# A change to a kernel

A Trainium2 kernel in raw Bass. Each change is traced through the code before it is run; then its result is given, and at the end why.

## The inputs

From the reference program:

~~~python
kernel_name = 'mk_flamingo_gated_d1_seqx_r8_8a0301'
~~~

The reference program's inputs, by name, type and shape:

~~~text
x: float32 [128, 64, 128]
ctx_1024: float32 [128, 64, 128]
g_xattn: float32 [1]
g_ffn: float32 [1]
L0_xattn_W_q: float32 [128, 128]
L0_xattn_b_q: float32 [128]
L0_xattn_W_k: float32 [128, 128]
L0_xattn_b_k: float32 [128]
L0_xattn_W_v: float32 [128, 128]
L0_xattn_b_v: float32 [128]
L0_xattn_W_o: float32 [128, 128]
L0_xattn_b_o: float32 [128]
L0_ffn_w_red: float32 [128, 16]
L0_ffn_wg: float32 [8, 16]
L0_ffn_W1: float32 [8, 128, 256]
L0_ffn_b1: float32 [8, 256]
L0_ffn_W2: float32 [8, 256, 128]
L0_ffn_b2: float32 [8, 128]
~~~

## The kernel

This version passes the check below. Parts that the changes do not touch are left out, as marked.

~~~python
from contextlib import ExitStack
import concourse.bass as bass
from concourse import mybir
ALU = mybir.AluOpType
ACT = mybir.ActivationFunctionType
F32 = mybir.dt.float32
BF16 = mybir.dt.bfloat16
U32 = mybir.dt.uint32
I32 = mybir.dt.int32
AX_X = mybir.AxisListType.X
P = 128
D = 128
H = 16
DK = D // H
S = 64
B = 128
N = B * S
CU = 4
CT = CU * P
NC = N // CT
NU = N // P
RT = 4
HI = H // RT
EPS = 1e-5
ISC = float(DK) ** -0.5
# ... lines 26 to 31 left out
NX = NE + 1
DX = D + NX
R_MEAN, R_RSTD, R_GATE, R_ID = DX - 1, DX, DX + 1, DX + 2
ROWS = N + P
NB = 16
LAG1, LAG2, LAGV, LAGO = 4, 10, 11, 12
# ... lines 38 to 42 left out
SLOTS = NU + LAGO
# ... lines 44 to 50 left out
def gated_block(nc, x, ctx_in, g_xattn, g_ffn, W_q, b_q, W_k, b_k, W_v, b_v, W_o, b_o, w_red, wg, W1, b1, W2, b2, out):
    es = ExitStack()
    with es:
        def sb(name, shape, dt=F32):
            return es.enter_context(nc.sbuf_tensor(name, shape, dt))
        def pb(name, shape, dt=F32):
            return es.enter_context(nc.psum_tensor(name, shape, dt))
        def sem(name):
            return es.enter_context(nc.semaphore(name))
        x_t = x.rearrange("(t two) s d -> (two s) t d", two=2)
        c_t = ctx_in.rearrange("(t two) s d -> (two s) t d", two=2)
        out_rows = out.rearrange("b s d -> (b s) d")
        records = nc.dram_tensor("records", [NE * ROWS + P, RW], F32, kind="Internal").ap()
        b2_parts = nc.dram_tensor("b2_parts", [3, NE * D], BF16, kind="Internal").ap()
        ident = sb("ident", [P, P])
        wq, wk = sb("wq", [P, D]), sb("wk", [P, D])
        wv = sb("wv", [P, 2, S])
        wqp, wkp = sb("wqp", [P, D]), sb("wkp", [P, D])
        brow, browp = sb("brow", [1, 2, D]), sb("browp", [1, 2, D])
        one, warm = sb("one", [1, 1]), sb("warm", [1, 1])
        b16 = sb("b16", [P, 2])
        bvc, bvb = sb("bvc", [P, 1]), sb("bvb", [P, D])
        bo, tgbo = sb("bo", [P, D]), sb("tgbo", [P, D])
        gx, tg, gf, tgf = (sb(n, [P, 1]) for n in ("gx", "tg", "gf", "tgf"))
# ... lines 75 to 81 stand in the diff
        par, bkp, upar = sb("par", [P, 2]), sb("bkp", [P, 2]), sb("upar", [P, CU, 2])
        mhalf = sb("mhalf", [P, CU])
        wred, wredT = sb("wred", [P, GD]), sb("wredT", [GD, P])
        wgs, wgn, wg2 = (sb(n, [NE, GD]) for n in ("wgs", "wgn", "wg2"))
        wgT = sb("wgT", [GD, NE])
        nrm = sb("nrm", [NE, 4])
        wmean = sb("wmean", [GD, 2])
        wc = sb("wc", [P, 32])
        w1 = sb("w1", [P, NE, HID])
        w2 = sb("w2", [P, NE, HH, D])
        w1l = sb("w1l", [P, NE, HID])
        bw = sb("bw", [P, 8])
        bhl = sb("bhl", [P, 3, 8], BF16)
        br = sb("br", [P, 2, 8])
        b2s = sb("b2s", [P, NE, D], BF16)
        pick = sb("pick", [P, P], BF16)
        tri, ones = sb("tri", [P, P], BF16), sb("ones", [P, P], BF16)
        XR = sb("XR", [P, NU, RW])
# ... lines 100 to 103 left out
        ve, rstd = sb("ve", [P, CU]), sb("rstd", [P, CU])
        std = [sb(f"std{i}", [P, CU]) for i in range(3)]
        gsq = [sb(f"gsq{i}", [P, CU]) for i in range(2)]
        gve, dev2, bmean = sb("gve", [P, CU]), sb("dev2", [P, D]), sb("bmean", [P, 2])
        xn = sb("xn", [P, CU, D])
        xT = [sb(f"xT{i}", [P, CT]) for i in range(2)]
        cT, xwT = sb("cT", [P, CT]), sb("xwT", [P, P])
        Qf = sb("Qf", [P, CT])
        qb = [sb(f"qb{i}", [P, CT], BF16) for i in range(2)]
        kb = sb("kb", [P, CT], BF16)
        kT = [sb(f"kT{i}", [P, CU, 2, 2, S]) for i in range(3)]
        Kd = [sb(f"Kd{i}", [P, HI, CT], BF16) for i in range(2)]
        Qd = [sb(f"Qd{i}", [P, 2, CT]) for i in range(3)]
        V = [sb(f"V{i}", [P, CU, H, 32]) for i in range(3)]
        mx = [sb(f"mx{i}", [P, RT, P // RT]) for i in range(2)]
# ... lines 119 to 125 stand in the diff
        oh = sb("oh", [P, NU, NE], BF16)
        pos = sb("pos", [P, NU], U32)
        gn = max(b - a for a, b in GROUPS)
        ex, ey, ky = (sb(n, [P, gn, NE]) for n in ("ex", "ey", "ky"))
        col = sb("col", [P, 6, gn])
        blank = sb("blank", [P, RW])
        eid, row = sb("eid", [P, NT], I32), sb("row", [P, NT], I32)
        tile_i, tile_no = sb("tile_i", [P, T1], I32), sb("tile_no", [P, T1])
        cmpt = sb("cmpt", [P, T1, NE])
        rowf, rsum = sb("rowf", [P, T1]), sb("rsum", [P, T1])
        tl = sb("tl", [P, 10, NE])
        ti = sb("ti", [P, 2, NE], I32)
        edge = sb("edge", [P, NE + 1])
        bpos = sb("bpos", [P, NE], I32)
        rr = [sb(f"rr{i}", [P, RW]) for i in range(NB)]
        fo = [sb(f"fo{i}", [P, D]) for i in range(NB)]
        fx = [sb(f"fx{i}", [P, D]) for i in range(2)]
        fxT = [sb(f"fxT{i}", [P, P]) for i in range(2)]
        w1s = [sb(f"w1s{i}", [P, HID]) for i in range(2)]
        fgT = [sb(f"fgT{i}", [P, HH, P]) for i in range(2)]
        sc = pb("sc", [P, RT, 512])
        pv = pb("pv", [P, 512])
        m0, m1, m2 = (pb(n, [P, 512]) for n in ("m0", "m1", "m2"))
        x_in = [sem(f"x_in{i}") for i in range(3)]
        c_in = [sem(f"c_in{i}") for i in range(2)]
        qk_in, w_in = sem("qk_in"), sem("w_in")
# ... lines 152 to 158 stand in the diff
        bhl_ok = sem("bhl_ok")
        chain = sem("chain")
        st_ok, mv_ok, ve_ok, rstd_ok, xn_ok, xb_ok = (
            sem(n) for n in ("st_ok", "mv_ok", "ve_ok", "rstd_ok", "xn_ok", "xb_ok"))
        xT_ps, cT_ps, xT_sb, cT_sb = (sem(n) for n in ("xT_ps", "cT_ps", "xT_sb", "cT_sb"))
        q_ps, k_ps, v_ps = (sem(n) for n in ("q_ps", "k_ps", "v_ps"))
        qb_ok, qf_ok, kb_ok, kT_ok, v_ok = (sem(n) for n in ("qb_ok", "qf_ok", "kb_ok", "kT_ok", "v_ok"))
        kd_in = [sem(f"kd_in{i}") for i in range(2)]
        qd_in = [sem(f"qd_in{i}") for i in range(3)]
# ... lines 168 to 174 stand in the diff
            sem(n) for n in ("wt_ps", "wt_ok", "woc_ps", "wox_ok", "std_ok", "peak_ok", "lead_ok"))
        diff_ok, ex_ok, oh_ok, cnt_ps, cnt_rd, pos_ok, gate_ok = (
            sem(n) for n in ("diff_ok", "ex_ok", "oh_ok", "cnt_ps", "cnt_rd", "pos_ok", "gate_ok"))
        rec_out, rec_late, fill_out, blank_out = (sem(n) for n in ("rec_out", "rec_late", "fill_out", "blank_out"))
        eid_ok, row_ok, bpos_ok = sem("eid_ok"), sem("row_ok"), sem("bpos_ok")
        r_in = [sem(f"r_in{i}") for i in range(NB)]
        scat = [sem(f"scat{i}") for i in range(NB)]
# ... lines 182 to 189 stand in the diff
            u = n % CU
            return slice(P * u + S * b, P * u + S * b + S)
        peak_at, lead_at, pick_at, count_at, place_at, gate_at = (
            {route_slots(g)[i]: g for g in range(LAST)} for i in range(6))
        gate_done_at = {k + (g < LAST - 1): g for k, g in gate_at.items()}
        sends = {8: (0, 4), 9: (3, 1), 10: (3, 1), 11: (3, 1), 12: (3, 1), 13: (3, 1), 14: (3, 1), 15: (8, 0), 16: (4, 4),
                 17: (4, 4), 18: (1, 7)}
        last_count = m0[:, 2 * P:2 * P + (GROUPS[LAST][1] - GROUPS[LAST][0] + 1) * NE]
        def first_of_four(i):
            return (i if i < T1 else i - T1) % 4 == 0
        def four(i):
            return range(i, min(i + 4, T1 if i < T1 else NT))
        block = es.enter_context(nc.Block())
        @block.sync
        def _(sp):
# ... lines 205 to 211 left out
            for p in range(2):
                sp.dma_start(wv[:, p, :].rearrange("k (h d) -> k h d", d=DK),
                             W_v.rearrange("k (h p d) -> p k h d", p=2, d=DK)[p]).then_inc(w_in, 16)
            sp.dma_start(wox[:, 0:D], W_o).then_inc(w_in, 16)
            sp.dma_start(gx[:, :], g_xattn.rearrange("(o n) -> o n", o=1).to_broadcast([P, 1])).then_inc(w_in, 16)
            sp.dma_start(gf[:, :], g_ffn.rearrange("(o n) -> o n", o=1).to_broadcast([P, 1])).then_inc(w_in, 16)
            sp.dma_start(bvc[:, :], b_v.rearrange("(n o) -> n o", o=1)).then_inc(w_in, 16)
            sp.dma_start(bo[:, :], b_o.rearrange("(o n) -> o n", o=1).to_broadcast([P, D])).then_inc(w_in, 16)
# ... lines 220 to 224 left out
            def weights(s):
                for e in range(2 * s - 2, 2 * s):
                    if 1 <= s < 5:
                        sp.dma_start(w1[:, e], W1[e]).then_inc(w1_in, 16)
                        sp.dma_start(w1l[:, e], W1[e, D - 1:D, :].to_broadcast([P, HID])).then_inc(w1_in, 16)
# ... lines 230 to 251 left out
            for s in range(NC):
# ... lines 253 to 259 left out
                for i in range(HI):
                    sp.dma_start(Kd[s % 2][i::HI, i, :], kb[i::HI, :]).then_inc(kd_in[s % 2], 16)
# ... lines 262 to 266 left out
                for i in range(HI):
                    sp.dma_start(Qd[s % 3][i::HI, i // 2, :], Qf[i::HI, :]).then_inc(qd_in[s % 3], 16)
# ... lines 269 to 272 left out
            def record(i):
# ... lines 274 to 276 left out
                if first_of_four(i):
                    row_of.update(zip(four(i), nc.values_load_multi_w_load_instructions(
                        row[0:1, four(i).start:four(i).stop], (mybir.EngineType.SP,), min_val=0, max_val=NE * ROWS,
                        skip_runtime_bounds_check_because="a count of rows, cut at the blank block's first")[1]))
# ... lines 281 to 293 left out
            sp.wait_ge(rec_late, 16 * (NU - EARLY))
# ... lines 295 to 300 left out
        def _(pool):
# ... lines 302 to 307 left out
            def deviation(c):
# ... lines 309 to 317 left out
                nc.gpsimd.tensor_tensor(std[c % 3][:, :], ve[:, :], rstd[:, :], ALU.mult).then_inc(std_ok, 1)
            def with_bias(c):
# ... lines 320 to 323 left out
                nc.gpsimd.tensor_tensor(X[:, CU * c:CU * c + CU, :], XC[c % 3][:, :, :],
                                        tgbo[:, :].rearrange("p (o d) -> p o d", o=1).to_broadcast([P, CU, D]),
                                        ALU.add).then_inc(xb_ok, 1)
            def norm(c):
                deviation(c)
                pool.wait_ge(xT_ps, c)
                for u in range(CU):
                    i = nc.gpsimd.tensor_scalar(xn[:, u, :], XC[c % 3][:, u, :], mv[c % 2][:, u, 0:1], rstd[:, u:u + 1],
                                                ALU.subtract, ALU.mult)
                i.then_inc(xn_ok, 1)
                with_bias(c)
            def gate_norm(c):
# ... lines 336 to 338 left out
                nc.gpsimd.tensor_scalar(gve[:, :], gsq[c % 2][:, :], 1.0 / D, EPS, ALU.mult, ALU.add).then_inc(gve_ok, 1)
# ... lines 340 to 345 left out
            def send(first, last):
                for u in range(first, last):
# ... lines 348 to 353 left out
            nc.gpsimd.memset(V[0][:, :, :, :], 0.0).then_inc(zero_p, 1)
            nc.gpsimd.memset(V[1][:, :, :, :], 0.0).then_inc(zero_p, 1)
# ... lines 356 to 359 left out
            nc.gpsimd.memset(V[2][:, :, :, :], 0.0).then_inc(zero_p, 1)
# ... lines 361 to 363 left out
            def constants():
# ... lines 365 to 374 left out
                nc.gpsimd.iota(pos[:, :].bitcast(I32), pattern=[[P, NU]], base=0, channel_multiplier=1).then_inc(pstep, 1)
# ... lines 376 to 384 left out
            def spread(c):
# ... lines 386 to 390 left out
                nc.gpsimd.tensor_tensor(MD[c % 2][:, :, :],
                                        mS[c % 2][:, :].rearrange("p (o t) -> p o t", o=1).to_broadcast([P, 2, P]),
                                        imask[:, :].rearrange("p (i o) -> p i o", o=1).to_broadcast([P, 2, P]),
                                        ALU.mult).then_inc(md_ok, 1)
# ... lines 395 to 420 left out
        def _(act):
# ... lines 422 to 428 left out
            def permuted(w, wp):
                nc.scalar.activation(wp[:, :].rearrange("p (t d i) -> p t d i", t=RT, d=DK),
                                     w[:, :].rearrange("p (t i d) -> p t d i", t=RT, d=DK), ACT.Copy).then_inc(perm_ok, 1)
            def permuted_biases():
                for i in range(2):
                    b_ = nc.scalar.activation(browp[:, i, :].rearrange("o (t d i) -> o t d i", t=RT, d=DK),
                                              brow[:, i, :].rearrange("o (t i d) -> o t d i", t=RT, d=DK), ACT.Copy)
                b_.then_inc(brow_ok, 1)
# ... lines 437 to 453 left out
            def squares(n):
                c, u = n // CU, n % CU
                act.wait_ge(x1_ok, n + 1)
# ... lines 457 to 473 left out
            def turned_weights():
                act.wait_ge(wt_ps, 1)
                nc.scalar.activation(wt[:, :, :].rearrange("p a c -> p (a c)"), pv[:, P:3 * P], ACT.Copy).then_inc(wt_ok, 1)
            def output_logits():
                act.wait_ge(woc_ps, 1)
                nc.scalar.activation(clog[:, :], pv[:, NX:2 * NX], ACT.Copy)
                nc.scalar.activation(wox[:, D:DX], pv[:, 0:NX], ACT.Copy).then_inc(wox_ok, 1)
# ... lines 481 to 485 left out
            def keys(s):
                act.wait_ge(k_ps, s + 1)
                if s >= 1:
                    act.wait_ge(kd_in[(s - 1) % 2], 16 * HI * ((s - 1) // 2 + 1))
# ... lines 490 to 496 left out
                i.then_inc(kT_ok, 1)
            def f_turned(k):
                act.wait_ge(f_tr, k + 1)
                if k >= 2:
                    act.wait_ge(f_h, k - 1)
                nc.scalar.activation(fxT[k % 2][:, :], sc[:, k % 2, 0:P], ACT.Copy).then_inc(f_xT, 1)
            def f_gelu(i):
                act.wait_ge(f_h, i + 1)
                if i >= 2:
                    act.wait_ge(f_o, i - 1)
                nc.scalar.activation(fgT[i % 2][:, :, :].rearrange("p m t -> p (m t)"), sc[:, 2 + i % 2, 0:HID],
                                     ACT.Gelu).then_inc(f_gT, 1)
            for k in range(SLOTS):
                s, j = k // CU, k % CU
                n = k - LAG2
                if 0 <= n < NU:
# ... lines 513 to 519 stand in the diff
                    nc.scalar.activation(pt[:, 2:4], sc[:, 2:4, 256:512], ACT.Exp).then_inc(pt_ok, 1)
                if k == 7:
                    gate_weights_end()
                if k == 0:
                    turned_context(0)
                    permuted(wq, wqp)
                    permuted_biases()
                    bias_columns()
                    keys(0)
                if j == 0 and s < NC:
                    act.wait_ge(xT_ps, s + 1)
                    if s >= 2:
                        act.wait_ge(xw_ps, s - 1)
                    nc.scalar.activation(xT[s % 2][:, :], m0[:, :], ACT.Copy).then_inc(xT_sb, 1)
                if k == 0:
                    keys_turned(0)
                    act.wait_ge(w_in, 16 * NWI)
                    nc.scalar.activation(tg[:, :], gx[:, :], ACT.Tanh)
                    nc.scalar.activation(tgf[:, :], gf[:, :], ACT.Tanh).then_inc(tg_ok, 1)
                if j == 0 and 1 <= s < NC:
                    turned_context(s)
                if j == 1 and 1 <= s < NC:
                    keys(s)
                    keys_turned(s)
                if j == 2 and s < NC:
                    act.wait_ge(q_ps, s + 1)
                    if s >= 2:
                        act.wait_ge(s1_ps, CU * (s - 1))
                    nc.scalar.activation(qb[s % 2][:, :], m0[:, :], ACT.Identity, bias=b16[:, 0:1], scale=ISC).then_inc(qb_ok, 1)
                    if s >= 1:
                        act.wait_ge(qd_in[(s - 1) % 3], 16 * HI * ((s - 1) // 3 + 1))
                    nc.scalar.activation(Qf[:, :], m0[:, :], ACT.Identity, bias=b16[:, 0:1], scale=ISC).then_inc(qf_ok, 1)
                if j == 3 and s < NC:
                    act.wait_ge(v_ps, s + 1)
# ... lines 554 to 560 stand in the diff
                                                 m1[r, :].rearrange("p (a d) -> p a d", d=DK), ACT.Copy)
                    i.then_inc(v_ok, 1)
                if j == 0 and 2 <= s < NC + 2:
                    act.wait_ge(mT_ps, s - 1)
                    if s >= 4:
                        act.wait_ge(md_ok, s - 3)
                    nc.scalar.activation(mS[s % 2][:, :], m2[:, 0:P], ACT.Copy, scale=-1.0).then_inc(mS_ok, 1)
                if j == 3 and 1 <= s < NC + 1:
                    act.wait_ge(xw_ps, s)
                    if s >= 2:
                        act.wait_ge(xwt_ps, s - 1)
                    nc.scalar.activation(xwT[:, :], m2[:, P:2 * P], ACT.Copy).then_inc(xwT_ok, 1)
                if k == 5:
                    reduced_weights()
                if k == 6:
                    turned_weights()
# ... lines 577 to 585 left out
                    f_turned(k - SLOTS + 2)
                if k == SLOTS - 1:
                    f_gelu(0)
            for k in range(2, NT + 1):
                if k < NT:
                    f_turned(k)
                if k == 2:
                    squares(NU - 1)
                f_gelu(k - 1)
                if k == 7:
                    gate_tanh(LAST)
        @block.vector
        def _(dve):
            vc = [0]
            def link(i):
# ... lines 601 to 609 stand in the diff
            nc.vector.memset(mx[0][:, :, :], 0.0)
            nc.vector.memset(mx[1][:, :, :], 0.0)
            nc.vector.memset(nrm[:, 3:4], 0.5)
            nc.vector.memset(wc[:, NX:32], 0.0)
            nc.vector.memset(wc[:, NE:NX], 1.0 / D)
            for i in range(2):
                nc.vector.memset(fx[i][:, D - 1:D], 1.0)
            nc.vector.memset(Qd[0][:, :, :], 0.0).then_inc(zero_v, 1)
            def stat(n):
                c, u = n // CU, n % CU
                if u == 0:
                    dve.wait_ge(x_in[c % 3], 16 * (c // 3 + 1))
                if c >= 1:
                    dve.wait_ge(mv_ok, n - CU + 1)
                nc.vector.bn_stats(st[:, u, :], XC[c % 3][:, u, :]).then_inc(st_ok, 1)
            def stat_sum(n):
                c, u = n // CU, n % CU
                dve.wait_ge(st_ok, n + 1)
                if c >= 2 and u == 0:
                    dve.wait_ge(xn_ok, c - 1)
                    dve.wait_ge(std_ok, c - 1)
                nc.vector.bn_aggr(mv[c % 2][:, u, :], st[:, u, :]).then_inc(mv_ok, 1)
                if u == CU - 1:
                    dve.wait_ge(mv_ok, n + 1)
                    if c >= 1:
                        dve.wait_ge(std_ok, c)
                    nc.vector.tensor_scalar_add(ve[:, :], mv[c % 2][:, :, 1], EPS).then_inc(ve_ok, 1)
            def norm(c):
# ... lines 638 to 640 left out
                for u in range(CU):
                    i = nc.vector.tensor_scalar(xn[:, u, :], XC[c % 3][:, u, :], mv[c % 2][:, u, 0:1], rstd[:, u:u + 1],
                                                ALU.subtract, ALU.mult)
                i.then_inc(xn_ok, 1)
            for n in range(CU):
                stat(n)
            for n in range(CU):
                stat_sum(n)
            nc.vector.memset(Kd[1][:, :, :].bitcast(U32), 0).then_inc(zero_v, 1)
            norm(0)
            for n in range(CU, 2 * CU):
                stat(n)
            for n in range(CU, 2 * CU):
                stat_sum(n)
            dve.wait_ge(w_in, 16 * NWI)
            nc.vector.tensor_copy(bvb[:, :], bvc[:, 0:1].to_broadcast([P, D])).then_inc(bvb_ok, 1)
            link(nc.vector.tensor_tensor(wg2[:, :], wgs[:, :], wgs[:, :], ALU.mult))
# ... lines 658 to 660 left out
            def bias_row():
                dve.wait_ge(bvo_ps, 1)
                link(nc.vector.tensor_tensor(tgbo[:, :], m2[:, 128:128 + D], bo[:, :], ALU.add))
                dve.wait_ge(tg_ok, 1)
                link(nc.vector.tensor_scalar(tgbo[:, :], tgbo[:, :], tg[:, 0:1], None, ALU.mult))
                link(nc.vector.tensor_reduce(bmean[:, 0:1], tgbo[:, :], AX_X, ALU.add))
                nc.vector.tensor_scalar_mul(bmean[:, 1:2], bmean[:, 0:1], 1.0 / D).then_inc(tgbo_ok, 1)
            def make_masks():
                with nc.allow_low_precision("zeros and ones"):
                    nc.vector.tensor_reduce(imask[:, :], ident[:, :].rearrange("p (a i l) -> p i a l", i=2, l=2),
                                            mybir.AxisListType.XY, ALU.add).then_inc(imask_ok, 1)
                link(nc.vector.tensor_reduce(usum[:, :].rearrange("p (a o) -> p a o", o=1),
                                             ident[:, :].rearrange("p (t a i) -> p a t i", t=RT, i=HI),
                                             mybir.AxisListType.XY, ALU.add))
                dve.wait_ge(par_ok, 1)
                link(nc.vector.tensor_tensor(upar[:, :, :], usum[:, 0:CU].rearrange("p (u o) -> p u o", o=1).to_broadcast([P, CU, 2]),
                                             par[:, :].rearrange("p (o l) -> p o l", o=1).to_broadcast([P, CU, 2]), ALU.mult))
# ... lines 678 to 683 stand in the diff
                link(nc.vector.reciprocal(nrm[:, 0:1], nrm[:, 2:3]))
                nc.vector.tensor_scalar(wgn[:, :], wgs[:, :], nrm[:, 0:1], None, ALU.mult).then_inc(wgn_ok, 1)
            def x_logits(c):
                dve.wait_ge(xwt_ps, c + 1)
                dve.wait_ge(mS_ok, c + 1)
                dve.wait_ge(std_ok, c + 1)
                nc.vector.tensor_tensor(XR[:, CU * c:CU * c + CU, D:D + NE],
                                        m2[:, 2 * P:3 * P].rearrange("p (u r) -> p u r", u=CU)[:, :, 0:NE],
                                        std[c % 3][:, :].rearrange("p (u o) -> p u o", o=1).to_broadcast([P, CU, NE]),
                                        ALU.mult).then_inc(lgx_ok, 1)
            def split_biases():
                dve.wait_ge(we_in, 16)
                link(nc.vector.tensor_copy(bhl[:, 0, :], bw[:, :]))
                link(nc.vector.tensor_tensor(br[:, 0, :], bw[:, :], bhl[:, 0, :], ALU.subtract))
                link(nc.vector.tensor_copy(bhl[:, 1, :], br[:, 0, :]))
                link(nc.vector.tensor_tensor(br[:, 1, :], br[:, 0, :], bhl[:, 1, :], ALU.subtract))
                nc.vector.tensor_copy(bhl[:, 2, :], br[:, 1, :]).then_inc(bhl_ok, 1)
            def wide(ap, m):
                return ap.rearrange("p (u o) -> p u o", o=1).to_broadcast([P, m, NE])
            def per_expert(ap, m):
                return ap.rearrange("p (o e) -> p o e", o=1).to_broadcast([P, m, NE])
            def route_peak(g):
# ... lines 706 to 708 left out
                dve.wait_ge(x1_ok, l)
                link(nc.vector.tensor_tensor(e_, XR[:, f:l, D:D + NE], per_expert(clog[:, 0:NE], m), ALU.add))
                nc.vector.tensor_reduce(c_[:, 0], e_, AX_X, ALU.max).then_inc(peak_ok, 1)
            def route_lead(g):
# ... lines 713 to 716 left out
                nc.vector.scalar_tensor_tensor(out=k_, in0=e_, scalar=0.0, in1=per_expert(rank[:, :], m), op0=ALU.is_equal,
                                               op1=ALU.mult).then_inc(lead_ok, 1)
# ... lines 719 to 732 left out
            def route_place(g):
# ... lines 734 to 737 left out
                link(nc.vector.tensor_tensor(k_, k_, oh[:, f:l, :], ALU.mult))
# ... lines 739 to 741 left out
                nc.vector.tensor_tensor(e_, e_, XR[:, f:l, R_RSTD:R_RSTD + 1].to_broadcast([P, m, NE]), ALU.mult).then_inc(diff_ok, 1)
            def route_gate(g):
# ... lines 744 to 747 left out
                if g == LAST:
                    e_, k_ = ey[:, 0:m, :], ky[:, 0:m, :]
                    link(nc.vector.tensor_scalar(k_, e_, -1.0, 1.0, ALU.mult, ALU.add))
                    link(nc.vector.reciprocal(k_, k_))
                    link(nc.vector.scalar_tensor_tensor(out=e_, in0=e_, scalar=1.0, in1=k_, op0=ALU.add, op1=ALU.mult))
                link(nc.vector.tensor_reduce(c_[:, 3], ey[:, 0:m, :], AX_X, ALU.add))
                link(nc.vector.reciprocal(c_[:, 4], c_[:, 3]))
                nc.vector.tensor_scalar(XR[:, f:l, R_GATE], c_[:, 4], tgf[:, 0:1], None, ALU.mult).then_inc(gate_ok, 1)
# ... lines 756 to 765 left out
            def tile_experts(first, count, ends):
                cm = cmpt[:, 0:count, :]
                link(nc.vector.tensor_tensor(cm, ends.rearrange("p (o e) -> p o e", o=1).to_broadcast([P, count, NE]),
                                             tile_no[:, 0:count].rearrange("p (t o) -> p t o", o=1).to_broadcast([P, count, NE]),
# ... lines 770 to 772 left out
            def tile_rows(first, count, jumps, shift):
                cm = cmpt[:, 0:count, :]
                link(nc.vector.tensor_tensor(cm, cm, jumps.rearrange("p (o e) -> p o e", o=1).to_broadcast([P, count, NE]),
                                             ALU.mult))
                link(nc.vector.tensor_scalar(rowf[:, 0:count], tile_no[:, 0:count], float(P), shift, ALU.mult, ALU.add))
# ... lines 778 to 781 left out
            def whole_tiles(part):
# ... lines 783 to 790 left out
                if part == 2:
                    nc.vector.memset(edge[:, 0:1], 0.0)
                    link(nc.vector.tensor_scalar_min(edge[:, 1:NE + 1], tl[:, 2, :], float(T1)))
                    link(nc.vector.tensor_scalar(tl[:, 4, :], tl[:, 0, :], float(-P), float(ROWS), ALU.mult, ALU.add))
# ... lines 795 to 799 left out
            def rest_tiles(part):
# ... lines 801 to 813 left out
                if part == 4:
                    nc.vector.memset(tl[:, 9, NE - 1:NE], float(NE * ROWS))
                    link(nc.vector.tensor_scalar(tl[:, 9, 0:NE - 1], tl[:, 9, 0:NE - 1], float(P), float(ROWS), ALU.mult, ALU.add))
                    link(nc.vector.tensor_scalar(tl[:, 4, 0:1], tl[:, 5, 0:1], float(P), None, ALU.mult))
# ... lines 818 to 821 left out
            def f_norm(i):
# ... lines 823 to 826 left out
                nc.vector.tensor_scalar(fx[p][:, 0:D - 1], rr[q][:, 0:D - 1], rr[q][:, R_MEAN:R_MEAN + 1], rr[q][:, R_RSTD:R_RSTD + 1],
                                        ALU.subtract, ALU.mult).then_inc(f_xn, 1)
            e_of = {}
            def f_weights(i):
                if first_of_four(i):
                    dve.wait_ge(eid_ok, 1 if i < T1 else 2)
                    e_of.update(zip(four(i), nc.values_load_multi_w_load_instructions(
                        eid[0:1, four(i).start:four(i).stop], (mybir.EngineType.DVE,), min_val=0, max_val=NE - 1,
                        skip_runtime_bounds_check_because="a count of experts, cut at the last one")[1]))
                if i == 0:
                    dve.wait_ge(bs_in, 32)
                if i >= 2:
                    dve.wait_ge(f_h, i - 1)
                nc.vector.tensor_copy(w1s[i % 2][:, :], w1[:, bass.ds(e_of.pop(i), 1), :].rearrange("p o h -> p (o h)")
                                      ).then_inc(f_w, 1)
            for k in range(SLOTS):
                s, j = k // CU, k % CU
                n = k - LAG1
                if 0 <= n < NU:
                    c, u = n // CU, n % CU
                    dve.wait_ge(s1_ps, n + 1)
                    if c >= 2 and u == 0:
                        dve.wait_ge(mT_ps, c - 1)
                    for t, done in ((0, mxa_ok), (2, mx_ok)):
                        nc.vector.tensor_reduce(mx[c % 2][:, t:t + 2, HI * u:HI * u + HI],
                                                sc[:, t:t + 2, 0:256].rearrange("p t (i k) -> p t i k", i=HI),
# ... lines 853 to 877 stand in the diff
                if k == 2:
                    bias_row()
                if 5 <= k < 7:
                    i = nc.vector.memset(Qd[2][:, k - 5, :], 0.0)
                    if k == 6:
# ... lines 883 to 888 stand in the diff
                    route_peak(peak_at[k])
                if k in lead_at:
                    route_lead(lead_at[k])
                if k in pick_at:
                    route_pick(pick_at[k])
                if k in count_at:
                    route_count(count_at[k], m0)
                if k in place_at:
                    route_place(place_at[k])
                listed = route_slots(LISTED)[3]
                for part, at in enumerate((listed, listed + 1, listed + 5, listed + 6, listed + 7)):
                    if k == at:
                        whole_tiles(part)
                if k in (SLOTS - 4, SLOTS - 3):
                    f_weights(k - SLOTS + 4)
                if k >= SLOTS - 3:
                    f_norm(k - SLOTS + 3)
            def f_end(i):
# ... lines 907 to 910 left out
                nc.vector.scalar_tensor_tensor(out=fo[q][:, :], in0=(m0, m1)[i % 2][:, 0:D], scalar=rr[q][:, R_GATE:R_GATE + 1],
                                               in1=rr[q][:, 0:D], op0=ALU.mult, op1=ALU.add).then_inc(f_out, 1)
# ... lines 913 to 932 left out
        def _(pe):
            def setup_attention():
                pe.wait_ge(brow_ok, 1)
# ... lines 936 to 939 left out
            def setup_out():
                pe.wait_ge(bvb_ok, 1)
                pe.wait_ge(b16_ok, 1)
                nc.tensor.matmul(m2[:, 128:128 + D], bvb[:, :], wox[:, 0:D], start=True, stop=True).then_inc(bvo_ps, 1)
# ... lines 944 to 949 left out
            def setup_turn():
                nc.tensor.transpose(pv[:, P:2 * P], wox[:, 0:D], ident[:, :])
                nc.tensor.transpose(pv[:, 2 * P:3 * P], tgbo[:, :], ident[:, :]).then_inc(wt_ps, 1)
            def setup_logits():
                pe.wait_ge(wt_ok, 1)
                pe.wait_ge(wc_ok, 1)
                for a in range(2):
                    i = nc.tensor.matmul(pv[:, NX * a:NX * a + NX], wt[:, a, :], wc[:, 0:NX], start=True, stop=True,
                                         skip_group_check=True)
# ... lines 959 to 962 left out
            def scores2(n):
                c, u = n // CU, n % CU
                for t in range(RT):
                    r = slice(32 * t, 32 * t + 32)
                    nc.tensor.matmul(sc[:, t, 256:512].rearrange("p (b i q) -> p i b q", b=2, i=2),
                                     usel[r, u, :, :].rearrange("r l k -> r (l k)"),
                                     MD[c % 2][r, :, :].rearrange("r i (b q) -> r i b q", b=2),
                                     start=True, stop=False, skip_group_check=True)
                for b in range(2):
                    for t in range(RT):
                        r = slice(32 * t, 32 * t + 32)
                        m = nc.tensor.matmul(sc[:, t, 256 + P * b:256 + P * b + P].rearrange("p (i q) -> p i q", i=2),
                                             kT[c % 3][r, u, b, :, :].rearrange("r l k -> r (l k)"),
                                             Qd[c % 3][r, :, tokens(n, b)], start=False, stop=True, skip_group_check=True)
                m.then_inc(s2_ps, 1)
            def scores1(n):
                c = n // CU
                for t in range(RT):
                    for b in range(2):
                        r, o = block_of(t, b)
                        m = nc.tensor.matmul(sc[o, t, 0:256].rearrange("p (i k) -> p i k", i=HI),
                                             qb[c % 2][r, tokens(n, b)], Kd[c % 2][r, :, tokens(n, b)],
                                             start=True, stop=True, skip_group_check=True)
                m.then_inc(s1_ps, 1)
            def peaks(k):
                n = k - LAG1
                if 0 <= n < NU:
                    c = n // CU
                    if n % CU == 0:
                        pe.wait_ge(qb_ok, c + 1)
                        pe.wait_ge(kd_in[c % 2], 16 * HI * (c // 2 + 1))
# ... lines 994 to 996 left out
            def scores(k):
                n = k - LAG2
                if 0 <= n < NU:
                    c = n // CU
                    if n % CU == 0:
                        pe.wait_ge(md_ok, c + 1)
                        pe.wait_ge(kT_ok, c + 1)
                        pe.wait_ge(qd_in[c % 3], 16 * HI * (c // 3 + 1))
                    if n == 0:
                        pe.wait_ge(sel_ok, 1)
                        pe.wait_ge(wc_ok, 1)
                    else:
                        pe.wait_ge(pt_ok, n)
                    pe.wait_ge(mx_ok, min(k - LAG1, NU))
                    scores2(n)
            def count(g, o):
                f, l = GROUPS[g]
                m = l - f
                pe.wait_ge(oh_ok, g + 1)
                nc.tensor.matmul(o[:, 0:m * NE], tri[:, :], oh[:, f:l, :].rearrange("p u e -> p (u e)"), start=True, stop=False,
                                 skip_group_check=True)
                for u in range(m):
                    i = nc.tensor.matmul(o[:, (u + 1) * NE:(m + 1) * NE].rearrange("p (w e) -> p w e", e=NE), ones[:, :],
                                         oh[:, f + u:f + u + 1, :].to_broadcast([P, m - u, NE]), start=False, stop=(u == m - 1),
                                         skip_group_check=True)
                i.then_inc(cnt_ps, 1)
# ... lines 1023 to 1058 stand in the diff
                if c >= 1:
                    pe.wait_ge(lgx_ok, c)
                for u in range(CU):
                    i = nc.tensor.matmul(m2[32 * u:32 * u + 32, P:2 * P], wc[:, :], xT[c % 2][:, P * u:P * u + P],
                                         start=True, stop=True, skip_group_check=True)
                i.then_inc(xw_ps, 1)
            def context(s):
                pe.wait_ge(c_in[s % 2], 16 * (s // 2 + 1))
                if s >= 1:
                    pe.wait_ge(v_ok, s)
                for u in range(CU):
                    i = nc.tensor.transpose(m1[:, P * u:P * u + P], C[s % 2][:, u, :], ident[:, :])
                i.then_inc(cT_ps, 1)
            def keys(s):
                pe.wait_ge(cT_sb, s + 1)
                if s == 0:
                    pe.wait_ge(perm_ok, 1)
# ... lines 1076 to 1079 left out
            def f_hidden(k):
# ... lines 1081 to 1083 left out
                for m in range(HH):
                    i = nc.tensor.matmul(sc[:, 2 + p, P * m:P * m + P],
                                         w1s[p][:, P * m:P * m + P],
                                         fxT[p][:, :], start=True, stop=True, skip_group_check=True)
                i.then_inc(f_h, 1)
            pe.wait_ge(ident_ok, 1)
            for k in range(SLOTS):
# ... lines 1091 to 1122 left out
                if j == 2 and s < NC:
                    pe.wait_ge(xT_sb, s + 1)
                    if s == 0:
                        pe.wait_ge(perm_ok, 2)
# ... lines 1127 to 1129 left out
                if j == 3 and s < NC:
                    pe.wait_ge(kb_ok, s + 1)
                    pe.wait_ge(kT_ok, s + 1)
                    for u in range(CU):
                        for b in range(2):
                            for p in range(2):
                                i = nc.tensor.matmul(m1[S * p:S * p + S, D * u + S * b:D * u + S * b + S],
                                                     cT[:, P * u + S * b:P * u + S * b + S], wv[:, p, :], start=True, stop=True,
                                                     skip_group_check=True)
# ... lines 1139 to 1157 left out
            def f_expert(k):
                e_of[k] = nc.values_load(eid[0:1, k:k + 1], (mybir.EngineType.PE,), min_val=0, max_val=NE - 1,
                                         skip_runtime_bounds_check_because="a count of experts, cut at the last one")
            def f_back(k):
# ... lines 1162 to 1167 left out
                nc.tensor.matmul(o, pick[:, :], b2s[:, bass.ds(e, 1), :].rearrange("p o c -> p (o c)"),
                                 start=True, stop=False, skip_group_check=True)
                for m in range(HH):
                    i = nc.tensor.matmul(o, fgT[p][:, m, :], w2[:, bass.ds(e, 1), m, :].rearrange("p o c -> p (o c)"),
                                         start=False, stop=(m == HH - 1), skip_group_check=True)
# ... lines 1173 to 1193 left out
def kernel(**inputs):
# ... lines 1195 to 1204 left out
    args.append(nc.dram_tensor("out_0", (B, S, D), F32, kind="ExternalOutput").ap())
# ... lines 1206 to 1208 left out
~~~

## The check

Each version is built for the chip and then run in the instruction-level simulator with its race detector on. The run must end, and the outputs must be finite and agree with the reference within bounds. A version can fail by a data race, a semaphore race, a deadlock, NaN or inf, wrong values, a read of memory that it has not written, or a refusal by the build. The simulator fills memory that was never written with NaN and refuses most reads of bytes that still belong to an earlier tile.

## Change 1, to the kernel above

~~~diff
--- before.py
+++ after.py
@@ -75,7 +75,7 @@
         wox = sb("wox", [P, DX])
         wt = sb("wt", [P, 2, P])
         clog = sb("clog", [P, NX])
-        kz = sb("kz", [P, 48])
+        hsel = sb("hsel", [P, 2])
         usum = sb("usum", [P, 8])
         usel = sb("usel", [P, CU, 2, S], BF16)
         imask = sb("imask", [P, 2], BF16)
@@ -119,7 +119,9 @@
         mS = [sb(f"mS{i}", [P, P], BF16) for i in range(2)]
         MD = [sb(f"MD{i}", [P, 2, P], BF16) for i in range(2)]
         PT = [sb(f"PT{i}", [P, H, S]) for i in range(2)]
-        rec = sb("rec", [P, P])
+        TV = sb("TV", [P, 2 * CU, 32])
+        rec = sb("rec", [P, 2 * CU, 2])
+        NV = sb("NV", [P, 2 * CU, 2, DK])
         OT = [sb(f"OT{i}", [P, P]) for i in range(2)]
         rank, ebase = sb("rank", [P, NE]), sb("ebase", [P, NE])
         base = [sb(f"base{i}", [P, NE]) for i in range(len(GROUPS))]
@@ -152,7 +154,7 @@
         we_in, bp_out, bs_in, w1_in, w1_ok = (sem(n) for n in ("we_in", "bp_out", "bs_in", "w1_in", "w1_ok"))
         ident_ok, const_ok, zero_v, zero_p = sem("ident_ok"), sem("const_ok"), sem("zero_v"), sem("zero_p")
         pstep, one_ok = sem("pstep"), sem("one_ok")
-        kz_ok, perm_ok, brow_ok, bvb_ok, sel_ok = (sem(n) for n in ("kz_ok", "perm_ok", "brow_ok", "bvb_ok", "sel_ok"))
+        hsel_ok, vden_ok, perm_ok, brow_ok, bvb_ok, sel_ok = (sem(n) for n in ("hsel_ok", "vden_ok", "perm_ok", "brow_ok", "bvb_ok", "sel_ok"))
         bcol_ps, b16_ok, tg_ok, bvo_ps, tgbo_ok = (sem(n) for n in ("bcol_ps", "b16_ok", "tg_ok", "bvo_ps", "tgbo_ok"))
         nrm_ok, wgn_ok, wgn_ps, wsum_ok, wgT_ok, wc_ps, wc_ok = (
             sem(n) for n in ("nrm_ok", "wgn_ok", "wgn_ps", "wsum_ok", "wgT_ok", "wc_ps", "wc_ok"))
@@ -168,7 +170,8 @@
         md_ok = sem("md_ok")
         imask_ok, par_ok, bkp_ok = sem("imask_ok"), sem("par_ok"), sem("bkp_ok")
         s1_ps, mxa_ok, mx_ok, mT_ps, mS_ok, s2_ps, pt_ok = (sem(n) for n in ("s1_ps", "mxa_ok", "mx_ok", "mT_ps", "mS_ok", "s2_ps", "pt_ok"))
-        pv_ps, rec_ok, ot_ok, x1_ok = (sem(n) for n in ("pv_ps", "rec_ok", "ot_ok", "x1_ok"))
+        pv_ps, tv_ok, rec_ok, nv_ok, ot_ok, po_ps, x1_ok = (
+            sem(n) for n in ("pv_ps", "tv_ok", "rec_ok", "nv_ok", "ot_ok", "po_ps", "x1_ok"))
         gsq_ok, gve_ok, g_pay, xw_ps, xwT_ok, xwt_ps, lgx_ok = (
             sem(n) for n in ("gsq_ok", "gve_ok", "g_pay", "xw_ps", "xwT_ok", "xwt_ps", "lgx_ok"))
         wt_ps, wt_ok, woc_ps, wox_ok, std_ok, peak_ok, lead_ok = (
@@ -182,8 +185,6 @@
         f_xn, f_tr, f_xT, f_h, f_w, f_gT, f_o, f_out = (
             sem(n) for n in ("f_xn", "f_tr", "f_xT", "f_h", "f_w", "f_gT", "f_o", "f_out"))
         NQK, NWI, NWE = 4, 9, 1 + NE
-        def pv_turn(k):
-            return k - LAGV + 1
         def block_of(t, b):
             return slice(32 * t, 32 * t + 32), slice(S * b, S * b + S)
         def tokens(n, b):
@@ -513,7 +514,7 @@
                     act.wait_ge(s2_ps, n + 1)
                     act.wait_ge(mxa_ok, min(k - LAG1 + 1, NU))
                     if n >= 2:
-                        act.wait_ge(pv_ps, pv_turn(n - 2 + LAGV))
+                        act.wait_ge(pv_ps, n - 1)
                     pt = PT[n % 2][:, :, :].rearrange("p (t i) q -> p t (i q)", t=RT)
                     nc.scalar.activation(pt[:, 0:2], sc[:, 0:2, 256:512], ACT.Exp)
                     act.wait_ge(mx_ok, min(k - LAG1 + 1, NU))
@@ -554,7 +555,7 @@
                     if s < 3:
                         act.wait_ge(zero_p, s + 1)
                     else:
-                        act.wait_ge(pv_ps, pv_turn(CU * (s - 3) + CU - 1 + LAGV))
+                        act.wait_ge(pv_ps, CU * (s - 2))
                     for p in range(2):
                         r = slice(S * p, S * p + S)
                         i = nc.scalar.activation(V[s % 3][r, :, :, DK * p:DK * p + DK].rearrange("p u h d -> p (u h) d"),
@@ -601,9 +602,9 @@
                 vc[0] += 1
                 i.then_inc(chain, 1)
                 dve.wait_ge(chain, vc[0])
-            link(nc.vector.memset(kz[:, :], 0.0))
-            nc.vector.memset(kz[0:S, 16:16 + DK], 1.0)
-            nc.vector.memset(kz[S:P, 16 + DK:32], 1.0).then_inc(kz_ok, 1)
+            link(nc.vector.memset(hsel[:, :], 0.0))
+            nc.vector.memset(hsel[0:S, 0:1], 1.0)
+            nc.vector.memset(hsel[S:P, 1:2], 1.0).then_inc(hsel_ok, 1)
             nc.vector.memset(Kd[0][:, :, :].bitcast(U32), 0).then_inc(zero_v, 1)
             dve.wait_ge(ident_ok, 1)
             nc.vector.tensor_reduce(par[:, :], ident[:, :].rearrange("p (a l) -> p l a", l=2), AX_X, ALU.add).then_inc(par_ok, 1)
@@ -678,6 +679,12 @@
                 nc.vector.tensor_copy(usel[:, :, :, :].rearrange("p u l k -> p (u l) k"),
                                       upar[:, :, :].rearrange("p u (l o) -> p (u l) o", o=1).to_broadcast([P, 2 * CU, S])
                                       ).then_inc(sel_ok, 1)
+            def v_sums(i):
+                dve.wait_ge(hsel_ok, 1)
+                dve.wait_ge(zero_p, i + 1)
+                nc.vector.tensor_copy(V[i][:, :, :, 2 * DK:2 * DK + 2].rearrange("p u h r -> p (u h) r"),
+                                      hsel[:, :].rearrange("p (o l) -> p o l", o=1).to_broadcast([P, CU * H, 2])
+                                      ).then_inc(vden_ok, 1)
             def gate_weights():
                 dve.wait_ge(nrm_ok, 2)
                 link(nc.vector.tensor_scalar_max(nrm[:, 2:3], nrm[:, 1:2], 1e-4))
@@ -853,25 +860,33 @@
                                                 AX_X, ALU.max).then_inc(done, 1)
                 n = k - LAGV
                 if 0 <= n < NU:
-                    dve.wait_ge(pv_ps, pv_turn(k))
-                    nc.vector.reciprocal(rec[:, :], pv[:, P:2 * P]).then_inc(rec_ok, 1)
+                    dve.wait_ge(pv_ps, n + 1)
+                    nc.vector.transpose(TV[:, :, :].rearrange("p a r -> p (a r)"), pv[:, 0:2 * P]).then_inc(tv_ok, 1)
                 n = k - LAGO
                 if 0 <= n < NU:
-                    dve.wait_ge(pv_ps, pv_turn(k))
+                    dve.wait_ge(po_ps, n + 1)
                     dve.wait_ge(xb_ok, n // CU + 1)
                     dve.wait_ge(lgx_ok, n // CU + 1)
                     nc.vector.scalar_tensor_tensor(out=XR[:, n, 0:DX], in0=pv[:, 2 * P:2 * P + DX], scalar=tg[:, 0:1], in1=XR[:, n, 0:DX],
                                                    op0=ALU.mult, op1=ALU.add).then_inc(x1_ok, 1)
                 n = k - LAGV
                 if 0 <= n < NU:
+                    dve.wait_ge(tv_ok, n + 1)
+                    nc.vector.reciprocal(rec[:, :, :], TV[:, :, 2 * DK:2 * DK + 2]).then_inc(rec_ok, 1)
+                if 2 * CU <= k + 6 < NU:
+                    stat_sum(k + 6)
+                if 0 <= n < NU:
                     dve.wait_ge(rec_ok, n + 1)
-                    nc.vector.tensor_tensor(OT[n % 2][:, :], pv[:, 0:P], rec[:, :], ALU.mult).then_inc(ot_ok, 1)
+                    nc.vector.tensor_tensor(NV[:, :, :, :], TV[:, :, 0:2 * DK].rearrange("p a (l d) -> p a l d", l=2),
+                                            rec[:, :, :].rearrange("p a (l o) -> p a l o", o=1).to_broadcast([P, 2 * CU, 2, DK]),
+                                            ALU.mult).then_inc(nv_ok, 1)
+                if 2 * CU <= k + 7 < NU:
+                    stat(k + 7)
+                if 0 <= n < NU:
+                    dve.wait_ge(nv_ok, n + 1)
+                    nc.vector.transpose(OT[n % 2][:, :], NV[:, :, :, :].rearrange("p a l d -> p (a l d)")).then_inc(ot_ok, 1)
                 if j == 1 and 2 <= s < NC + 2:
                     x_logits(s - 2)
-                if 2 * CU <= k + 6 < NU:
-                    stat_sum(k + 6)
-                if 2 * CU <= k + 7 < NU:
-                    stat(k + 7)
                 if k == 1:
                     gate_weights()
                     make_masks()
@@ -883,6 +898,8 @@
                         i.then_inc(zero_v, 1)
                 if k == 10:
                     split_biases()
+                if k in (3, 4, 7):
+                    v_sums((3, 4, 7).index(k))
                 if k in gate_done_at:
                     route_gate(gate_done_at[k])
                 if k in peak_at:
@@ -1023,36 +1040,31 @@
             def values(k):
                 n, no = k - LAGV, k - LAGO
                 if k == LAGV:
-                    pe.wait_ge(kz_ok, 1)
+                    pe.wait_ge(vden_ok, 3)
                     pe.wait_ge(wox_ok, 1)
-                if no >= 1:
-                    pe.wait_ge(x1_ok, min(no, NU))
-                if no >= 0:
-                    pe.wait_ge(ot_ok, min(no + 1, NU))
-                last = None
                 if 0 <= n < NU:
                     c, u = n // CU, n % CU
                     pe.wait_ge(pt_ok, n + 1)
                     if u == 0:
                         pe.wait_ge(v_ok, c + 1)
+                    if n >= 1:
+                        pe.wait_ge(tv_ok, n)
                     vf = V[c % 3][:, :, :, :].rearrange("p u h r -> p (u h r)")
-                    for i in range(2):
-                        for t in range(RT):
-                            nc.tensor.matmul(pv[32 * t:32 * t + 32, P:2 * P].rearrange("p (b q) -> p b q", b=2),
-                                             kz[:, 16 - 16 * i:48 - 16 * i], PT[n % 2][:, HI * t + i:HI * t + HI:2, :],
-                                             start=(i == 0), stop=False, skip_group_check=True)
                     for i in range(2):
                         for b in range(2):
                             for t in range(RT):
-                                at = 32 * (H * u + 8 * b + 2 * t + i) - 16 * i
-                                last = nc.tensor.matmul(pv[32 * t:32 * t + 32, S * b:S * b + S], vf[:, at:at + 32],
-                                                        PT[n % 2][:, HI * t + 2 * b + i, :], start=False, stop=(i == 1),
-                                                        skip_group_check=True)
+                                at = 32 * (H * u + 8 * b + 2 * t + i)
+                                m = nc.tensor.matmul(
+                                    pv[32 * t:32 * t + 32, P * b:P * b + P].rearrange("p (h i q) -> p i h q", h=2, i=2)[:, i],
+                                    vf[:, at:at + 32], PT[n % 2][:, HI * t + 2 * b + i, :].rearrange("p (h q) -> p h q", h=2),
+                                    start=True, stop=True, skip_group_check=True)
+                    m.then_inc(pv_ps, 1)
                 if 0 <= no < NU:
-                    last = nc.tensor.matmul(pv[:, 2 * P:2 * P + DX], OT[no % 2][:, :], wox[:, :], start=True, stop=True,
-                                            skip_group_check=True)
-                if last is not None:
-                    last.then_inc(pv_ps, 1)
+                    pe.wait_ge(ot_ok, no + 1)
+                    if no >= 1:
+                        pe.wait_ge(x1_ok, no)
+                    nc.tensor.matmul(pv[:, 2 * P:2 * P + DX], OT[no % 2][:, :], wox[:, :], start=True, stop=True,
+                                     skip_group_check=True).then_inc(po_ps, 1)
             def x_logits(c):
                 pe.wait_ge(xT_sb, c + 1)
                 pe.wait_ge(wc_ok, 1)
~~~

### Trace

1. Hunks in order.
 - `kz` becomes `hsel [P,2]`.
 - `rec [P,P]` becomes `TV [P,8,32]`, `rec [P,8,2]` and `NV [P,8,2,8]`.
 - `kz_ok` becomes `hsel_ok` and `vden_ok`; `tv_ok`, `nv_ok` and `po_ps` are new; `pv_turn` goes.
 - ACT: the two waits on `pv_ps` get plain counts.
 - DVE setup: memsets of `hsel`.
 - New `v_sums(i)`: writes `V[i][..., 16:18]`, called at k = 3, 4, 7.
 - DVE slot: `reciprocal` and `tensor_tensor` on `pv` become transpose, reciprocal, multiply, transpose; `stat_sum` and `stat` move up.
 - PE `values(k)`: the denominator matmuls go, PV output takes `pv[:, 0:256]`, the out product stays in `pv[:, 256:256+DX]`, and each gets its own semaphore. The two waits at the head go or move.

2. Arithmetic of the new layout. PV writes partition `32*t + r` and column `128b + 64h + 32i + q`, from `"p (h i q) -> p i h q"` with q = 32. Row r is a column of V: 0..7 for l=0, 8..15 for l=1, 16 and 17 from `hsel`, the rest zero. A 32x32 block transpose gives `TV[32t+q, a, r]` with a = 4b+2h+i, eight blocks. `NV` has flat column 64b+32h+16i+8l+d. Its block transpose gives `OT[32t+16i+8l+d, 64b+32h+q]`, which is channel (4t+2i+l)*8+d and token 64b+query. V's pair index is `8*b + 2*t + i`, with head 2*pair+l, so the heads agree. The Trainium skill says the Vector transpose works on independent 32x32 blocks, which is what this layout assumes. Values are right.

3. Are the denominators right? Column 16 is 1 on partitions 0:64 and column 17 on 64:128. V is block diagonal in the same halves, so r = 16+l sums the exponentials of head l. `rec` broadcasts over d with matching l. This closes.

4. Who writes V[.., 16:18] before PE reads it? `v_sums(i)` waits `zero_p, i + 1`, after the pool memset of V[i]; ACT writes only columns 0:16, as `DK * p:DK * p + DK` shows. PE waits `vden_ok, 3` at k = 11, after the calls at k = 3, 4, 7. The `hsel` zero fill is linked before the ones, and `hsel_ok` rides on the last memset of a strict FIFO engine. This closes.

5. Counts on ACT. `PT[n%2]` was last read by PV(n-2), whose completion makes `pv_ps` = n-1; the wait is `n - 1`. `V[s%3]` was last read by n = 4(s-3)+3, giving 4(s-2); the wait is `CU * (s - 2)`. Both agree, since `pv_ps` now rises once per PV only.

6. Reuse of DVE buffers. `TV`: NV(n) reads it and OT(n) waits `nv_ok, n + 1` before the next slot's transpose. `OT[n%2]`: before OT(n) at slot k, DVE waited `po_ps, no + 1` = n, so out(n-1) and therefore out(n-2) are complete. `NV`: NV(n+1) follows later instructions whose completion DVE awaits. These close.

7. Moved statistics. `stat_sum(k+6)` waits `st_ok, n + 1` = k+7, met by `stat(k+6)` in slot k-1; first trip k = 2 needs stat(8), issued at k = 1. `stat(k+7)` waits `mv_ok` k+4, met by slot k-2's sum. No cycle appears in the printed lines.

8. PSUM legality. Each PV matmul is a complete group with `start=True, stop=True`, so clearing bits on bank and quadrant loses no open sum. The output is 64 columns in one bank. DVE takes one PSUM input per instruction.

9. Bank use of `pv`. `pv = pb("pv", [P, 512])` is 2048 bytes per partition: exactly one bank. Both PV (columns 0:256) and the out product (from 256) live there, over all four quadrants. The Trainium skill's PSUM page says two engines on one bank and quadrant at once collide even at disjoint columns, and that the guard must be by bank. Is every PE write ordered against every DVE read?

10. Slot k = 12: n = 1, no = 0. PE waits `tv_ok, 1`, writes PV(1), increments `pv_ps` to 2. It then executes `pe.wait_ge(ot_ok, no + 1)`, that is `ot_ok` ≥ 1; `no >= 1` is false. Then it writes `pv[:, 2 * P:2 * P + DX]`. DVE in slot 11 made OT(0) and `ot_ok` = 1, and in slot 12 waits `pv_ps, 2` and reads `pv[:, 0:2 * P]` in the transpose, incrementing `tv_ok` to 2. The out matmul waits for nothing that follows this transpose: `ot_ok` 1 precedes it. The transpose waits only for PV(1), not for `po_ps`. So the out(0) write and the transpose(1) read of one bank are unordered, and both become ready when PV(1) completes.

11. Middle trip k = 20: n = 9, no = 8. Out(8) waits `ot_ok, 9` and `x1_ok, 8`; both come from DVE slot 19. Transpose(9) in slot 20 waits `pv_ps, 10`. Again neither follows the other. Could another wait order them? Inside `values` only those two lines stand between `m.then_inc(pv_ps, 1)` and the out matmul, so no unseen PE line can intervene.

12. A second place. In slot k DVE reads `pv[:, 2 * P:2 * P + DX]` in `scalar_tensor_tensor` after `po_ps`. PE in slot k+1 starts PV(n+1) after `tv_ok, n + 1`, which DVE signals before that read; `x1_ok` for it is awaited only later, before out(no+1). The printed `mx_ok` wait in `scores` at k+1 counts reductions up to slot k, which come before the transpose. PV(n+1) can write the bank during that read; other waits in slot k+1 on PE are partly left out, so this one is weaker than step 10. At the last out, k = SLOTS-1, no PV remains, so the step 10 overlap stops there.

13. Was the removed form guarding this? The former `values` waited `x1_ok` and `ot_ok` at its head, before any write, and raised `pv_ps` once after the last matmul of the turn, out product included; DVE read `pv` only after that. The scheme of turns on one bank is what the change drops. Similarly, ACT waits `mxa_ok` and `mx_ok` before reading the other half of the `sc` banks, which guards by bank.

14. Weighing. Layout, counts, initialisation and buffer reuse hold. The missing order in step 10 exists from slot 12 in every trip that has both PV and out; step 12 adds another possible one. The bytes are disjoint, so only the bank rule is broken, and numerical output need not suffer. The forecast is a data race reported as a PSUM bank conflict on `pv` between the out matmul and the Vector transpose.

Verdict before the run: it fails with a data race (chance of passing: 9 in 100).

### Result

The version failed with a data race.

~~~text
PsumBankConflict: PSUM bank conflict (core 0): DVE READ(pv) and the earlier PE WRITE(pv) both use PSUM bank 4, partitions 0-31, and nothing orders them: the earlier instruction is PE instruction #239 and engine DVE is only synchronized with PE instructions through #238.
Prior Instruction I-6632 :  PE Matmult wait:S[ot_ok]>=1 out=[dt.float32@pv_set+256:[[512, 128], [1, 137]]] in=[dt.float32@wox_set:[[137, 128], [1, 137]], dt.float32@OT0_set:[[128, 128], [1, 128]]] start_tensor_calc=True stop_tensor_calc=True tile_size=(128, 128) tile_position=(0, 0)  update:S[po_ps]++1
Current Instruction I-3609 : DVE StreamTranspose wait:S[pv_ps]>=2 out=[dt.float32@TV_set:[[256, 128], [1, 256]]] in=[dt.float32@pv_set:[[512, 128], [1, 256]]]  update:S[tv_ok]++1
~~~

## Trying a fix

Step 10 found it: PE #239 is out(0), behind `ot_ok` >= 1, and the Vector transpose waits only `pv_ps` >= 2, so bank 4 is unguarded. Step 12's PV write beside the residual read needs the same cure: all writes, then all reads, as the banks are taken.

~~~diff
--- before.py
+++ after.py
@@ -862,4 +862,6 @@
                 if 0 <= n < NU:
                     dve.wait_ge(pv_ps, n + 1)
+                    if n >= 1:
+                        dve.wait_ge(po_ps, n)
                     nc.vector.transpose(TV[:, :, :].rearrange("p a r -> p (a r)"), pv[:, 0:2 * P]).then_inc(tv_ok, 1)
                 n = k - LAGO
@@ -1043,4 +1045,6 @@
                     pe.wait_ge(vden_ok, 3)
                     pe.wait_ge(wox_ok, 1)
+                if no >= 1:
+                    pe.wait_ge(x1_ok, no)
                 if 0 <= n < NU:
                     c, u = n // CU, n % CU
@@ -1062,6 +1066,4 @@
                 if 0 <= no < NU:
                     pe.wait_ge(ot_ok, no + 1)
-                    if no >= 1:
-                        pe.wait_ge(x1_ok, no)
                     nc.tensor.matmul(pv[:, 2 * P:2 * P + DX], OT[no % 2][:, :], wox[:, :], start=True, stop=True,
                                      skip_group_check=True).then_inc(po_ps, 1)
~~~

Transpose(n) now follows PV(n) and out(n-1); PV(n) follows the residual read of n-2 through `x1_ok` >= n-1. In slot 12 both writes need only slot 11's Vector work, so no cycle arises, and the last out follows its transpose through `ot_ok`. The remaining risk is a second fault behind the first, perhaps in the moved statistics or the late `v_sums`, whose Pool side is left out. Chance of passing: 85 in 100.

The patched version passed the check.

The run confirms a build with no bank conflict, other race or deadlock, and values within bounds; the patched version was not run on a chip. It cures the fault and keeps the new layout and `po_ps`. It gives up the overlaps of out(n-1) with the transpose and of PV(n+1) with the residual read; neither the added `po_ps` wait nor the moved `x1_ok` wait was tested alone. The forecast's "whose Pool side is left out" is too wide: the `V` memsets that raise `zero_p` are printed.

## Why change 1 failed

The deciding rule comes from the Trainium skill's PSUM page: guard by bank and quadrant, since disjoint columns do not help. Before the change, one increment on the turn's last matmul released every Vector read of `pv`, and `ot_ok` and, once an earlier out product existed, `x1_ok` were awaited before any write of the next turn. A chip could be harmed as well: the page measures `PSUM_COLLISION`, status 1004 and mostly wrong colliding reads for a matmul write against a Vector read (this kernel not run on one).

The trace in hindsight. Steps 9 and 10 decided it, naming the exact pair, slot and counts.

False: step 7, "met by slot k-2's sum". `mv_ok` k+4 comes from `stat_sum(k+3)`, in slot k-3 (setup on the first trips).

Step 2, "pair index is `8*b + 2*t + i`, with head 2*pair+l": b is the batch element; the head is 2*(2t+i)+l, as its own channel 4t+2i+l shows.

Step 10, "both become ready when PV(1) completes": out(0) needs PV(1) only issued ahead of it, and `ot_ok` 1; only the transpose waits for PV(1) to complete. The missing order stands all the same.

Step 14, "numerical output need not suffer": on a chip colliding reads mostly return wrong data.

Step 12's second overlap, PV(n+1) against the `scalar_tensor_tensor` read, is likely but was not shown by a run, and partly rests on left-out waits. The patched version lacks it: `x1_ok` is awaited before PV. Its pass supports the layout, the moved statistics and the separate counts of `pv_ps` and `po_ps`, all of which it keeps.

To carry over. When one completion count over a shared PSUM bank is split into several, check each Vector or Scalar access of that bank against every matmul write to it in the same turn and the next, by bank and quadrant rather than by column.
